# Two layers: SSD, causal attention, mixture of experts, selective scan, feed-forward

A Trainium2 kernel in Tile, and a series of changes to it. Each change is traced through the code, then its result is given.

The kernel walks 2048 tokens in four chunks of 512, first through `ssd`, `attention` and `experts`, then through `scan` and `feed`, keeping the residual in `xc`. Attention works in two passes for each group of four heads: `maxima` finds the row maxima, and `weighted` forms exponentials of transposed scores and sums the values weighted by them in `po`. Scores land in PSUM tag `b`, two banks for each of two slots, except the diagonal scores of `maxima`, which land in tag `a`; exponentials and the SSD tiles `ssd_r` and `ssd_m` share the four-slot tag `t1024`. Semaphores generated from each tile's reads and writes order the engines, and a slot passes on when its last accessor is done. The pools `consts`, `residual`, `small`, `weights0`, `keep0` and `work0` are open together in the first layer, and the Trainium skill's page "SBUF — State Buffer" gives about 208 KiB usable per partition.

## The inputs

The reference program's inputs, by name, type and shape:

~~~text
L0_attn_u: float32 [1, 2048, 128]
L0_attn_W_in: float32 [1064, 128]
L0_attn_conv_w: float32 [288, 1, 4]
L0_attn_conv_b: float32 [288]
L0_attn_dt_bias: float32 [8]
L0_attn_A_log: float32 [8]
L0_attn_D_param: float32 [8]
L0_attn_ln_gamma: float32 [256]
L0_attn_ln_beta: float32 [256]
L0_attn_W_gate: float32 [256, 256]
L0_attn_b_gate: float32 [256]
L0_attn_W_out: float32 [128, 512]
L0_ffn_ln1_w: float32 [128]
L0_ffn_ln1_b: float32 [128]
L0_ffn_ln2_w: float32 [128]
L0_ffn_ln2_b: float32 [128]
L0_ffn_Wqkv: float32 [128, 384]
L0_ffn_bqkv: float32 [384]
L0_ffn_Wo: float32 [128, 128]
L0_ffn_bo: float32 [128]
L0_ffn_gate_W: float32 [128, 8]
L0_ffn_fc1_w: float32 [8, 512, 128]
L0_ffn_fc1_b: float32 [8, 512]
L0_ffn_fc2_w: float32 [8, 128, 512]
L0_ffn_fc2_b: float32 [8, 128]
L1_attn_in_proj_w: float32 [128, 512]
L1_attn_in_proj_b: float32 [512]
L1_attn_conv_w: float32 [256, 1, 4]
L1_attn_conv_b: float32 [256]
L1_attn_x_proj_w: float32 [256, 288]
L1_attn_x_proj_b: float32 [288]
L1_attn_dt_proj_w: float32 [16, 256]
L1_attn_dt_proj_b: float32 [256]
L1_attn_D: float32 [256]
L1_attn_out_proj_w: float32 [256, 128]
L1_attn_out_proj_b: float32 [128]
L1_ffn_w1_w: float32 [512, 128]
L1_ffn_w1_s: float32 [512]
L1_ffn_w2_w: float32 [512, 128]
L1_ffn_w2_s: float32 [512]
L1_ffn_h1_w: float32 [512, 512]
L1_ffn_h1_s: float32 [512]
L1_ffn_h2_w: float32 [512, 512]
L1_ffn_h2_s: float32 [512]
L1_ffn_w3_w: float32 [128, 512]
L1_ffn_w3_s: float32 [128]
~~~

## The kernel

This version passes the check below.

~~~python
from contextlib import ExitStack
import numpy as np
import concourse.bacc as bacc
import concourse.bass as bass
import concourse.tile as tile
from concourse import mybir
from concourse._compat import with_exitstack
from concourse.bass_utils import run_bass_kernel_spmd
from concourse.masks import make_identity
F32 = mybir.dt.float32
AF = mybir.ActivationFunctionType
ALU = mybir.AluOpType
AX = mybir.AxisListType
P = 128
T = 2048
D = 128
C = 512
NC = T // C
NB = C // P
EPS = 1e-5
DI = 256
NH0, HD0, DS = 8, 32, 16
XBC = DI + 2 * DS
NH, HD = 16, 8
NG = 4
MASKED = -1e30
NE, FF = 8, 512
NF = FF // P
_COLS = [
    ("ln_gamma", 2), ("ln_beta", 2), ("b_gate", 2), ("ln1_w", 1), ("ln1_b", 1), ("ln2_w", 1), ("ln2_b", 1),
    ("bq", NG), ("bk", NG), ("fc1_b", NE * NF), ("fc2_b", NE), ("in_b", 4), ("conv_w", 8), ("conv_b", 2),
    ("bd_b", 1), ("u_b", 2), ("dt_b", 2), ("D", 2), ("w1_s", 4), ("w2_s", 4), ("h1_s", 4), ("h2_s", 4),
]
COL = {}
_n = 0
for _name, _w in _COLS:
    COL[_name] = (_n, _w)
    _n += _w
NCOL = _n
_ROWS = [
    ("conv_b", XBC), ("dt_bias", NH0), ("A_log", NH0), ("D_param", NH0),
    ("bv", D), ("bo", D), ("out_b", D), ("w3_s", D),
]
ROW = {}
_n = 0
for _name, _w in _ROWS:
    ROW[_name] = (_n, _w)
    _n += _w
NROW = _n
@with_exitstack
def two_layers(ctx: ExitStack, tc: tile.TileContext, a: dict, out: bass.AP):
    nc = tc.nc
    cp = ctx.enter_context(tc.tile_pool(name="consts", bufs=1))
    xp = ctx.enter_context(tc.tile_pool(name="residual", bufs=2))
    sp = ctx.enter_context(tc.tile_pool(name="small", bufs=2))
    ps = ctx.enter_context(tc.tile_pool(name="psum", bufs=2, space=bass.MemoryType.PSUM))
    def psum(tag, shape):
        return ps.tile(shape, F32, tag=tag, name=f"ps_{tag}")
    x_in = a["x"].rearrange("(c b p) d -> c p b d", b=NB, p=P)
    x_out = out.rearrange("(c b p) d -> c p b d", b=NB, p=P)
    xc = [xp.tile([P, NB, D], F32, tag=f"x{c}", name=f"x{c}", bufs=1) for c in range(NC)]
    nc.sync.dma_start(xc[0], x_in[0])
    cols = cp.tile([P, NCOL], F32, name="cols")
    rows = cp.tile([P, NROW], F32, name="rows")
    nc.scalar.dma_start(rows, a["rows"].partition_broadcast(P))
    nc.scalar.dma_start(cols, a["cols"])
    def load(pool, name, shape, pattern=None, **sizes):
        t = pool.tile(shape, F32, name=name)
        nc.sync.dma_start(t, a[name].rearrange(pattern, **sizes) if pattern else a[name])
        return t
    def col(name, i=0, n=P):
        at = COL[name][0] + i
        return cols[:n, at : at + 1]
    def row(name, n=P):
        at, w = ROW[name]
        return rows[:n, at : at + w]
    ident = cp.tile([P, P], F32, name="ident")
    make_identity(nc, ident)
    ones = cp.tile([P, P], F32, name="ones")
    nc.gpsimd.memset(ones, 1.0)
    eps = cp.tile([P, 1], F32, name="eps")
    nc.gpsimd.memset(eps, EPS)
    def select(t, pattern, base, mult, op, fill):
        nc.gpsimd.affine_select(out=t, in_=t, pattern=pattern, base=base, channel_multiplier=mult, compare_op=op, fill=fill)
    upto = cp.tile([P, P], F32, name="upto")
    nc.gpsimd.memset(upto, 1.0)
    select(upto, [[1, P]], 0, -1, ALU.is_ge, 0.0)
    after = cp.tile([P, P], F32, name="after")
    nc.gpsimd.memset(after, 1.0)
    select(after, [[-1, P]], 0, 1, ALU.is_gt, 0.0)
    cmask = cp.tile([P, C], F32, name="cmask")
    nc.gpsimd.memset(cmask, 0.0)
    select(cmask, [[-1, C]], C - P, 1, ALU.is_ge, MASKED)
    before8 = cp.tile([P, NE, NE], F32, name="before8")
    nc.gpsimd.memset(before8, 1.0)
    select(before8, [[1, NE], [-1, NE]], 0, 0, ALU.is_gt, 0.0)
    sel9 = ident.rearrange("p (j c) -> p j c", c=32)[:, :, 0 : HD + 1]
    def picks(pool, n):
        t = pool.tile([n, n, P], F32, name="pick")
        nc.gpsimd.memset(t, 0.0)
        select(t, [[-1, n], [0, P]], 0, 1, ALU.not_equal, 1.0)
        return t
    def layernorm(dst, src, width=D):
        st = sp.tile([P, NB, 6], F32, tag="st", name="st")
        mv = sp.tile([P, NB, 2], F32, tag="mv", name="mv")
        rs = sp.tile([P, NB], F32, tag="rs", name="rs")
        for b in range(NB):
            nc.vector.bn_stats(st[:, b, :], src[:, b, :])
            nc.vector.bn_aggr(mv[:, b, :], st[:, b, :])
        nc.scalar.activation(rs, mv[:, :, 1], AF.Sqrt, bias=eps)
        nc.vector.reciprocal(rs, rs)
        for b in range(NB):
            nc.vector.tensor_scalar(
                dst[:, b, :], src[:, b, :], mv[:, b, 0:1], rs[:, b : b + 1], ALU.subtract, ALU.mult
            )
    def transposed(src):
        pt = psum("a", [P, C])
        for b in range(NB):
            nc.tensor.transpose(pt[:, b * P : (b + 1) * P], src[:, b, :], ident)
        return pt
    def softplus(wk, dst, v, shape, tag):
        e = wk.tile(shape, F32, tag=f"{tag}_e", name=f"{tag}_e", bufs=1)
        u = wk.tile(shape, F32, tag=f"{tag}_u", name=f"{tag}_u", bufs=1)
        nc.scalar.activation(e, v, AF.Abs)
        nc.scalar.activation(e, e, AF.Exp, scale=-1.0)
        nc.vector.tensor_scalar(u, e, 1.0, None, ALU.add)
        nc.vector.scalar_tensor_tensor(e, u, -1.0, e, ALU.add, ALU.subtract)
        nc.scalar.activation(u, u, AF.Ln)
        nc.vector.tensor_tensor(u, u, e, ALU.subtract)
        nc.vector.scalar_tensor_tensor(dst, v, 0.0, u, ALU.max, ALU.add)
    with ExitStack() as layer:
        wp = layer.enter_context(tc.tile_pool(name="weights0", bufs=1))
        keep = layer.enter_context(tc.tile_pool(name="keep0", bufs=1))
        wk = layer.enter_context(tc.tile_pool(name="work0", bufs=2))
        a_row = wp.tile([P, NH0], F32, name="a_row")
        nc.scalar.activation(a_row, row("A_log"), AF.Exp)
        nc.vector.tensor_scalar(a_row, a_row, -1.0, None, ALU.mult)
        w_tap = wp.tile([P, 4, XBC], F32, name="w_tap")
        nc.scalar.dma_start(w_tap.rearrange("p k o -> p (k o)"), a["taps"].partition_broadcast(P))
        w_xbc = load(wp, "w_xbc", [P, XBC])
        nc.vector.tensor_tensor(w_tap, w_tap, w_xbc.unsqueeze(1).to_broadcast([P, 4, XBC]), ALU.mult)
        w_dt = load(wp, "w_dt", [P, NH0])
        w_zx = load(wp, "w_zx", [P, 2 * DI])
        w_gate = load(wp, "w_gate", [P, 2, DI], "(k p) o -> p k o", p=P)
        w_out = load(wp, "w_out", [P, 4, D], "(k p) o -> p k o", p=P)
        w_k = load(wp, "w_k", [P, NG, P], "p (g o) -> p g o", g=NG)
        w_q = load(wp, "w_q", [P, NG, P], "p (g o) -> p g o", g=NG)
        w_v = load(wp, "w_v", [P, D])
        w_o = load(wp, "w_o", [P, D])
        w_eg = load(wp, "w_eg", [P, NE])
        nc.sync.dma_start(xc[1], x_in[1])
        fc1 = load(wp, "fc1", [P, NE, FF], "e p f -> p e f")
        fc2 = load(wp, "fc2", [P, NE, NF, D], "e (k p) d -> p e k d", p=P)
        for c in range(2, NC):
            nc.sync.dma_start(xc[c], x_in[c])
        kT = keep.tile([P, NG, T], F32, name="kT")
        v0 = keep.tile([P, NH, 32], F32, name="v0")
        nc.gpsimd.memset(v0, 0.0)
        nc.gpsimd.memset(v0[:, :, HD : HD + 1], 1.0)
        vv = keep.tile([P, T // P - 1, NH, HD + 1], F32, name="vv")
        nc.gpsimd.memset(vv, 1.0)
        mpad = [keep.tile([P, NB, P], F32, tag=f"mpad{i}", name=f"mpad{i}") for i in range(2)]
        for t in mpad:
            nc.gpsimd.memset(t, 0.0)
        halo = keep.tile([P, 3], F32, name="halo")
        nc.gpsimd.memset(halo, 0.0)
        pick = picks(keep, NE)
        state = [None]
        def ssd(c):
            x = xc[c]
            xn = wk.tile([P, NB, D], F32, tag="xn", name="xn")
            layernorm(xn, x)
            pt = transposed(xn)
            nT = wk.tile([P, 3 + C], F32, tag="nT0", name="nT0", bufs=1)
            nc.vector.tensor_copy(nT[:, 0:3], halo)
            nc.scalar.copy(nT[:, 3:], pt)
            nc.vector.tensor_copy(halo, nT[:, C : C + 3])
            feat = wk.tile([P, 4, C], F32, tag="big", name="feat")
            for j in range(2):
                pz = psum("a", [P, C])
                nc.tensor.matmul(pz, w_zx[:, j * P : (j + 1) * P], nT[:, 3:], start=True, stop=True)
                px = psum("c", [P, C])
                nc.tensor.matmul(px, w_zx[:, DI + j * P : DI + (j + 1) * P], nT[:, 3:], start=True, stop=True)
                sz = wk.tile([P, C], F32, tag="t512", name="sz0")
                nc.scalar.activation(sz, pz, AF.Silu)
                nc.vector.tensor_tensor(feat[:, j, :], sz, px, ALU.mult)
            pd = psum("a", [P, NB, NH0])
            for b in range(NB):
                nc.tensor.matmul(pd[:, b, :], nT[:, 3 + b * P : 3 + (b + 1) * P], w_dt, start=True, stop=True)
            dtv = sp.tile([P, NB, NH0], F32, tag="dtv", name="dtv")
            dt = sp.tile([P, NB, NH0], F32, tag="dt", name="dt")
            da = sp.tile([P, NB, NH0], F32, tag="da", name="da")
            nc.vector.tensor_tensor(dtv, pd, row("dt_bias").unsqueeze(1).to_broadcast([P, NB, NH0]), ALU.add)
            softplus(wk, dt, dtv, [P, NB, NH0], "sp0")
            nc.vector.tensor_tensor(da, dt, a_row.unsqueeze(1).to_broadcast([P, NB, NH0]), ALU.mult)
            pe = psum("a", [P, 2, NB * NH0])
            daf = da.rearrange("p b h -> p (b h)")
            nc.tensor.matmul(pe[:, 0, :], upto, daf, start=True, stop=True)
            nc.tensor.matmul(pe[:, 1, :], ones, daf, start=True, stop=True)
            dec = sp.tile([P, 2, NB, NH0], F32, tag="dec", name="dec")
            nc.scalar.activation(dec.rearrange("p k b h -> p k (b h)"), pe, AF.Exp)
            y = wk.tile([P, NB, DI], F32, tag="y0", name="y0", bufs=1)
            hd = [P, NH0, HD0]
            for b in range(NB):
                pc = psum("a", [P, XBC])
                for k in range(4):
                    nc.tensor.matmul(pc, nT[:, b * P + k : (b + 1) * P + k], w_tap[:, k, :], start=k == 0, stop=False)
                nc.tensor.matmul(pc, ones[0:1, :], row("conv_b", 1), start=False, stop=True)
                xbc = wk.tile([P, XBC], F32, tag="xbc", name="xbc")
                nc.scalar.activation(xbc, pc, AF.Silu)
                xh = xbc[:, 0:DI].rearrange("p (h q) -> p h q", h=NH0)
                pb = psum("c", [DS, 2, P])
                for j in range(2):
                    nc.tensor.matmul(pb[:, j, :], xbc[:, DI + j * DS : DI + (j + 1) * DS], ident, start=True, stop=True)
                bcT = wk.tile([DS, 2, P], F32, tag="bcT", name="bcT")
                nc.vector.tensor_copy(bcT, pb)
                pcb = psum("c", [P, P])
                nc.tensor.matmul(pcb, bcT[:, 0, :], bcT[:, 1, :], start=True, stop=True)
                cb = wk.tile([P, P], F32, tag="cb", name="cb")
                nc.vector.tensor_tensor(cb, pcb, upto, ALU.mult)
                r = wk.tile([P, NH0, P], F32, tag="t1024", name="ssd_r", bufs=4)
                nc.gpsimd.tensor_tensor(
                    r,
                    da[:, b, :].unsqueeze(2).to_broadcast([P, NH0, P]),
                    upto.unsqueeze(1).to_broadcast([P, NH0, P]),
                    ALU.mult,
                )
                pr = psum("b", [P, 2, 4 * P])
                for j in range(2):
                    nc.tensor.matmul(
                        pr[:, j, :], after, r[:, 4 * j : 4 * j + 4, :].rearrange("p h t -> p (h t)"), start=True, stop=True
                    )
                m = wk.tile([P, NH0, P], F32, tag="t1024", name="ssd_m", bufs=4)
                nc.scalar.activation(m.rearrange("p h t -> p (h t)"), pr.rearrange("p j t -> p (j t)"), AF.Exp)
                wd = sp.tile([P, NH0], F32, tag="wd", name="wd")
                nc.vector.tensor_tensor(wd, dt[:, b, :], m[:, :, P - 1], ALU.mult)
                nc.vector.tensor_tensor(m, m, cb.unsqueeze(1).to_broadcast([P, NH0, P]), ALU.mult)
                xdt = wk.tile(hd, F32, tag="xdt", name="xdt")
                nc.gpsimd.tensor_tensor(xdt, xh, dt[:, b, :].unsqueeze(2).to_broadcast(hd), ALU.mult)
                xw = wk.tile(hd, F32, tag="xw", name="xw")
                nc.gpsimd.tensor_tensor(xw, xh, wd.unsqueeze(2).to_broadcast(hd), ALU.mult)
                xd = wk.tile(hd, F32, tag="xd", name="xd")
                nc.gpsimd.tensor_tensor(xd, xh, row("D_param").unsqueeze(2).to_broadcast(hd), ALU.mult)
                py = psum("c", hd)
                for h in range(NH0):
                    nc.tensor.matmul(py[:, h, :], m[:, h, :], xdt[:, h, :], start=True, stop=True)
                yb = y[:, b, :].rearrange("p (h q) -> p h q", h=NH0)
                nc.vector.tensor_tensor(yb, xd, py, ALU.add)
                old = state[0]
                if old is not None:
                    pi = psum("a", hd)
                    nc.tensor.matmul(
                        pi.rearrange("p h q -> p (h q)"), bcT[:, 1, :], old.rearrange("p h q -> p (h q)"), start=True, stop=True
                    )
                    yi = wk.tile(hd, F32, tag="yi", name="yi")
                    nc.vector.tensor_tensor(yi, pi, dec[:, 0, b, :].unsqueeze(2).to_broadcast(hd), ALU.mult)
                    nc.gpsimd.tensor_tensor(yb, yb, yi, ALU.add)
                pn = psum("a", [DS, NH0, HD0])
                nc.tensor.matmul(
                    pn.rearrange("p h q -> p (h q)"), xbc[:, DI : DI + DS], xw.rearrange("p h q -> p (h q)"), start=True, stop=True
                )
                new = sp.tile([DS, NH0, HD0], F32, tag="state", name="state")
                if old is None:
                    nc.vector.tensor_copy(new, pn)
                else:
                    nc.vector.tensor_tensor(
                        new, old, dec[:DS, 1, b, :].unsqueeze(2).to_broadcast([DS, NH0, HD0]), ALU.mult
                    )
                    nc.vector.tensor_tensor(new, new, pn, ALU.add)
                state[0] = new
            layernorm(y, y, DI)
            yT = feat[:, 2:4, :]
            for j in range(2):
                pt = transposed(y[:, :, j * P : (j + 1) * P])
                nc.vector.tensor_scalar(yT[:, j, :], pt, col("ln_gamma", j), col("ln_beta", j), ALU.mult, ALU.add)
            gates = []
            for j in range(2):
                pg = psum("a", [P, C])
                for k in range(2):
                    nc.tensor.matmul(pg, w_gate[:, k, j * P : (j + 1) * P], yT[:, k, :], start=k == 0, stop=k == 1)
                gates.append(wk.tile([P, C], F32, tag="t512", name="gate0"))
                nc.scalar.activation(gates[j], pg, AF.Sigmoid, bias=col("b_gate", j))
            for j in range(2):
                nc.gpsimd.tensor_tensor(yT[:, j, :], yT[:, j, :], gates[j], ALU.mult)
            po = psum("c", [P, NB, D])
            for b in range(NB):
                for k in range(4):
                    nc.tensor.matmul(po[:, b, :], feat[:, k, b * P : (b + 1) * P], w_out[:, k, :], start=k == 0, stop=k == 3)
            nc.vector.tensor_tensor(x, x, po, ALU.add)
        def attention(c):
            x = xc[c]
            xn = xp.tile([P, NB, D], F32, tag="xa", name="xa")
            layernorm(xn, x)
            nx = wk.tile([P, NB, D], F32, tag="xn", name="xn")
            layernorm(nx, xn)
            pt = transposed(nx)
            nT = wk.tile([P, C], F32, tag="nT", name="nT")
            nc.vector.tensor_scalar(nT, pt, col("ln1_w"), col("ln1_b"), ALU.mult, ALU.add)
            cs = slice(c * C, (c + 1) * C)
            qT = wk.tile([P, NG, C], F32, tag="big", name="qT")
            for g in range(NG):
                pk = psum("a", [P, C])
                nc.tensor.matmul(pk, w_k[:, g, :], nT, start=True, stop=True)
                nc.scalar.activation(kT[:, g, cs], pk, AF.Identity, bias=col("bk", g))
                pq = psum("c", [P, C])
                nc.tensor.matmul(pq, w_q[:, g, :], nT, start=True, stop=True)
                nc.vector.tensor_scalar(qT[:, g, :], pq, col("bq", g), None, ALU.add)
            for b in range(NB):
                pv = psum("c", [P, NH, HD])
                pvf = pv.rearrange("p h d -> p (h d)")
                nc.tensor.matmul(pvf, nT[:, b * P : (b + 1) * P], w_v, start=True, stop=False)
                nc.tensor.matmul(pvf, ones[0:1, :], row("bv", 1), start=False, stop=True)
                kb = c * NB + b
                nc.scalar.copy((v0 if kb == 0 else vv[:, kb - 1])[:, :, 0:HD], pv)
            att = wk.tile([P, NB, NG, 4, HD], F32, tag="att", name="att", bufs=1)
            def maxima(g):
                mp = mpad[g % 2]
                for r in range(NB):
                    w = (r + 1) * P
                    top = sp.tile([P, 4, c + 1], F32, tag="top", name="top", bufs=4)
                    def scores(dst, i, k0, n, r=r):
                        h = slice(32 * i, 32 * i + HD)
                        nc.tensor.matmul(
                            dst, qT[h, g, r * P : (r + 1) * P], kT[h, g, k0 : k0 + n], start=True, stop=True
                        )
                    for kc in range(c):
                        for i in range(0, 4, 2):
                            pss = psum("b", [P, 2, C])
                            for j in range(2):
                                scores(pss[:, j, :], i + j, kc * C, C)
                            nc.vector.tensor_reduce(top[:, i : i + 2, kc], pss, AX.X, ALU.max)
                    for i in range(4):
                        pss = psum("a", [P, C])
                        scores(pss[:, 0:w], i, c * C, w)
                        junk = wk.tile([P, C], F32, tag="junk", name="junk", bufs=1)
                        nc.vector.tensor_tensor_reduce(
                            junk[:, 0:w], pss[:, 0:w], cmask[:, C - w : C], 1.0, MASKED, ALU.add, ALU.max, top[:, i, c : c + 1]
                        )
                    nc.vector.tensor_reduce(
                        mp[:, r, :].rearrange("p (i q) -> p i q", i=4)[:, :, HD], top, AX.X, ALU.max, negate=True
                    )
                pm = transposed(mp)
                qm = wk.tile([P, C], F32, tag="qm", name="qm")
                nc.vector.tensor_tensor(qm, qT[:, g, :], pm, ALU.add)
                return qm
            def weighted(g, qm):
                nk = (c + 1) * NB
                po = psum("c", [P, C])
                for kb in range(nk):
                    r = max(kb - c * NB, 0)
                    q0 = r * P
                    for i in range(0, 4, 2):
                        pss = psum("b", [P, 2, C])
                        for j in range(2):
                            h = slice(32 * (i + j), 32 * (i + j) + HD + 1)
                            nc.tensor.matmul(
                                pss[:, j, q0:], kT[h, g, kb * P : (kb + 1) * P], qm[h, q0:], start=True, stop=True
                            )
                        pr = wk.tile([P, 2, C], F32, tag="t1024", name="probs", bufs=4)
                        nc.scalar.activation(pr[:, :, q0:], pss[:, :, q0:], AF.Exp, scale=float(1.0 / np.sqrt(np.float32(HD))))
                        if kb >= c * NB:
                            select(pr[:, :, q0 : q0 + P], [[0, 2], [1, P]], 0, -1, ALU.is_ge, 0.0)
                        for j in range(2):
                            h = 4 * g + i + j
                            v = v0[:, h, :] if kb == 0 else vv[:, kb - 1, h, :]
                            o = po[32 * (i + j) : 32 * (i + j) + v.shape[1], q0:]
                            nc.tensor.matmul(o, v, pr[:, j, q0:], start=kb == 0, stop=kb == nk - 1)
                os = wk.tile([P, C], F32, tag="t512", name="os")
                nc.vector.tensor_copy(os, po)
                pa = psum("a", [P, NB, 4, HD + 1])
                for b in range(NB):
                    nc.tensor.matmul(pa[:, b], os[:, b * P : (b + 1) * P], sel9, start=True, stop=True)
                rc = sp.tile([P, NB, 4], F32, tag="rc", name="rc")
                nc.vector.reciprocal(rc, pa[:, :, :, HD])
                nc.vector.tensor_tensor(
                    att[:, :, g], pa[:, :, :, 0:HD], rc.unsqueeze(3).to_broadcast([P, NB, 4, HD]), ALU.mult
                )
            qm = maxima(0)
            for g in range(NG):
                now = qm
                if g + 1 < NG:
                    qm = maxima(g + 1)
                weighted(g, now)
            pt = transposed(att.rearrange("p b g i d -> p b (g i d)"))
            aT = wk.tile([P, C], F32, tag="t512", name="aT")
            nc.vector.tensor_copy(aT, pt)
            po = psum("c", [P, NB, D])
            for b in range(NB):
                nc.tensor.matmul(po[:, b, :], aT[:, b * P : (b + 1) * P], w_o, start=True, stop=False)
                nc.tensor.matmul(po[:, b, :], ones[0:1, :], row("bo", 1), start=False, stop=True)
            nc.vector.tensor_tensor(xn, xn, po, ALU.add)
            nc.gpsimd.tensor_tensor(x, x, xn, ALU.add)
            return xn
        def experts(c, xa):
            x = xc[c]
            nx = wk.tile([P, NB, D], F32, tag="xn", name="xn")
            layernorm(nx, xa)
            pt = transposed(nx)
            nT = wk.tile([P, C], F32, tag="nT", name="nT")
            nc.vector.tensor_scalar(nT, pt, col("ln2_w"), col("ln2_b"), ALU.mult, ALU.add)
            pl = psum("a", [P, NB, NE])
            for b in range(NB):
                nc.tensor.matmul(pl[:, b, :], nT[:, b * P : (b + 1) * P], w_eg, start=True, stop=True)
            lg = sp.tile([P, NB, NE], F32, tag="lg", name="lg")
            nc.vector.tensor_copy(lg, pl)
            full = [P, NB, NE, NE]
            other = lg.unsqueeze(2).to_broadcast(full)
            own = lg.unsqueeze(3).to_broadcast(full)
            gt = sp.tile(full, F32, tag="gt", name="gt", bufs=1)
            eq = sp.tile(full, F32, tag="eq", name="eq", bufs=1)
            nc.vector.tensor_tensor(gt, other, own, ALU.is_gt)
            nc.vector.tensor_tensor(eq, other, own, ALU.is_equal)
            nc.vector.tensor_tensor(eq, eq, before8.unsqueeze(1).to_broadcast(full), ALU.mult)
            nc.vector.tensor_tensor(gt, gt, eq, ALU.add)
            rank = sp.tile([P, NB, NE], F32, tag="rank", name="rank")
            nc.vector.tensor_reduce(rank, gt, AX.X, ALU.add)
            top = sp.tile([P, NB], F32, tag="etop", name="etop")
            nc.vector.tensor_reduce(top, lg, AX.X, ALU.max)
            ge = sp.tile([P, NB, NE], F32, tag="ge", name="ge")
            nc.vector.tensor_tensor(ge, lg, top.unsqueeze(2).to_broadcast([P, NB, NE]), ALU.subtract)
            nc.scalar.activation(ge, ge, AF.Exp)
            nc.vector.scalar_tensor_tensor(ge, rank, 1.5, ge, ALU.is_lt, ALU.mult)
            nc.vector.tensor_reduce(top, ge, AX.X, ALU.add)
            nc.vector.reciprocal(top, top)
            nc.vector.tensor_tensor(ge, ge, top.unsqueeze(2).to_broadcast([P, NB, NE]), ALU.mult)
            pgt = psum("a", [NE, C])
            for b in range(NB):
                nc.tensor.matmul(pgt[:, b * P : (b + 1) * P], ge[:, b, :], ident, start=True, stop=True)
            gT = sp.tile([NE, C], F32, tag="gT", name="gT")
            nc.vector.tensor_copy(gT, pgt)
            acc = wk.tile([P, C], F32, tag="acc", name="acc", bufs=1)
            for e in range(NE):
                pg = psum("a", [P, C])
                nc.tensor.matmul(pg, pick[:NE, e, :], gT, start=True, stop=True)
                gb = wk.tile([P, C], F32, tag="t512", name="gb")
                nc.vector.tensor_copy(gb, pg)
                h = wk.tile([P, NF, C], F32, tag="big", name="h")
                for f in range(NF):
                    ph = psum("b", [P, C])
                    nc.tensor.matmul(ph, fc1[:, e, f * P : (f + 1) * P], nT, start=True, stop=True)
                    nc.scalar.activation(h[:, f, :], ph, AF.Gelu, bias=col("fc1_b", e * NF + f))
                py = psum("c", [P, C])
                for f in range(NF):
                    nc.tensor.matmul(py, fc2[:, e, f, :], h[:, f, :], start=f == 0, stop=f == NF - 1)
                dst = acc if e == 0 else wk.tile([P, C], F32, tag="ye", name="ye")
                nc.vector.scalar_tensor_tensor(dst, py, col("fc2_b", e), gb, ALU.add, ALU.mult)
                if e:
                    nc.gpsimd.tensor_tensor(acc, acc, dst, ALU.add)
            pt = psum("a", [P, NB, D])
            for b in range(NB):
                nc.tensor.transpose(pt[:, b, :], acc[:, b * P : (b + 1) * P], ident)
            nc.vector.tensor_tensor(x, x, pt, ALU.add)
        for c in range(NC):
            ssd(c)
            experts(c, attention(c))
    with ExitStack() as layer:
        wp = layer.enter_context(tc.tile_pool(name="weights1", bufs=1))
        keep = layer.enter_context(tc.tile_pool(name="keep1", bufs=1))
        wk = layer.enter_context(tc.tile_pool(name="work1", bufs=2))
        w_in1 = load(wp, "w_in1", [P, 4 * P])
        w_bd = load(wp, "w_bd", [P, 2, 2 * DS], "(k p) o -> p k o", p=P)
        w_u = load(wp, "w_u", [P, 2, DI], "(k p) o -> p k o", p=P)
        w_dt1 = load(wp, "w_dt1", [2 * DS, DI])
        w_out1 = load(wp, "w_out1", [P, 2, D], "(k p) o -> p k o", p=P)
        w1 = load(wp, "w1", [P, FF])
        w2 = load(wp, "w2", [P, FF])
        h1 = load(wp, "h1", [P, NF, FF], "(k p) o -> p k o", p=P)
        h2 = load(wp, "h2", [P, NF, FF], "(k p) o -> p k o", p=P)
        w3 = load(wp, "w3", [P, NF, D], "(k p) o -> p k o", p=P)
        halo = keep.tile([P, 2, 3], F32, name="halo")
        nc.gpsimd.memset(halo, 0.0)
        hlast = keep.tile([P, 2, DS], F32, name="hlast")
        nc.gpsimd.memset(hlast, 0.0)
        pick = picks(keep, DS)
        def scan(c):
            x = xc[c]
            nx = wk.tile([P, NB, D], F32, tag="xn", name="xn")
            layernorm(nx, x)
            pt = transposed(nx)
            nT = wk.tile([P, C], F32, tag="nT", name="nT")
            nc.vector.tensor_copy(nT, pt)
            two = [P, 2, C]
            xi = wk.tile([P, 2, 3 + C], F32, tag="xi", name="xi", bufs=1)
            sz = wk.tile(two, F32, tag="sz", name="sz", bufs=1)
            nc.vector.tensor_copy(xi[:, :, 0:3], halo)
            for j in range(4):
                pi = psum("a", [P, C])
                nc.tensor.matmul(pi, w_in1[:, j * P : (j + 1) * P], nT, start=True, stop=True)
                if j < 2:
                    nc.vector.tensor_scalar(xi[:, j, 3:], pi, col("in_b", j), None, ALU.add)
                else:
                    nc.scalar.activation(sz[:, j - 2, :], pi, AF.Silu, bias=col("in_b", j))
            nc.vector.tensor_copy(halo, xi[:, :, C : C + 3])
            xs = wk.tile(two, F32, tag="xs", name="xs", bufs=1)
            for j in range(2):
                nc.vector.tensor_scalar(xs[:, j, :], xi[:, j, 0:C], col("conv_w", 4 * j), None, ALU.mult)
                for k in range(1, 4):
                    nc.vector.scalar_tensor_tensor(
                        xs[:, j, :], xi[:, j, k : k + C], col("conv_w", 4 * j + k), xs[:, j, :], ALU.mult, ALU.add
                    )
                nc.scalar.activation(xs[:, j, :], xs[:, j, :], AF.Silu, bias=col("conv_b", j))
            pb = psum("a", [2 * DS, C])
            for k in range(2):
                nc.tensor.matmul(pb, w_bd[:, k, :], xs[:, k, :], start=k == 0, stop=k == 1)
            bd = wk.tile([2 * DS, C], F32, tag="bd", name="bd")
            nc.vector.tensor_scalar(bd, pb, col("bd_b", 0, 2 * DS), None, ALU.add)
            u = wk.tile(two, F32, tag="u", name="u", bufs=1)
            dl = wk.tile(two, F32, tag="dl", name="dl", bufs=1)
            dv = wk.tile(two, F32, tag="y0", name="dv", bufs=1)
            for j in range(2):
                pu = psum("a", [P, C])
                for k in range(2):
                    nc.tensor.matmul(pu, w_u[:, k, j * P : (j + 1) * P], xs[:, k, :], start=k == 0, stop=k == 1)
                nc.scalar.activation(u[:, j, :], pu, AF.Identity, bias=col("u_b", j))
                pd = psum("c", [P, C])
                nc.tensor.matmul(pd, w_dt1[:, j * P : (j + 1) * P], bd, start=True, stop=True)
                nc.vector.tensor_scalar(dv[:, j, :], pd, col("dt_b", j), None, ALU.add)
            softplus(wk, dl, dv, two, "sp1")
            du = wk.tile(two, F32, tag="yT", name="du", bufs=1)
            nc.vector.tensor_tensor(du, dl, u, ALU.mult)
            py = [psum("c", [P, C]) for _ in range(2)]
            for n in range(DS):
                pbn = psum("a", [P, C])
                nc.tensor.matmul(pbn, pick[:, n, :], bd[:DS, :], start=True, stop=True)
                da = wk.tile(two, F32, tag="da1", name="da1")
                nc.scalar.activation(da, dl, AF.Exp, scale=-float(n + 1))
                db = wk.tile(two, F32, tag="db1", name="db1")
                nc.vector.tensor_tensor(db, du, pbn.unsqueeze(1).to_broadcast(two), ALU.mult)
                hs = wk.tile(two, F32, tag="hs", name="hs")
                for j in range(2):
                    nc.vector.tensor_tensor_scan(
                        hs[:, j, :], da[:, j, :], db[:, j, :], hlast[:, j, n : n + 1], ALU.mult, ALU.add
                    )
                    nc.tensor.matmul(py[j], ident, hs[:, j, :], start=n == 0, stop=n == DS - 1)
                if c + 1 < NC:
                    nc.gpsimd.tensor_copy(hlast[:, :, n], hs[:, :, C - 1])
            for j in range(2):
                nc.vector.scalar_tensor_tensor(u[:, j, :], u[:, j, :], col("D", j), py[j], ALU.mult, ALU.add)
            nc.gpsimd.tensor_tensor(u, u, sz, ALU.mult)
            po = psum("c", [P, NB, D])
            for b in range(NB):
                for k in range(2):
                    nc.tensor.matmul(po[:, b, :], u[:, k, b * P : (b + 1) * P], w_out1[:, k, :], start=k == 0, stop=False)
                nc.tensor.matmul(po[:, b, :], ones[0:1, :], row("out_b", 1), start=False, stop=True)
            nc.vector.tensor_tensor(x, x, po, ALU.add)
        def feed(c):
            x = xc[c]
            nx = wk.tile([P, NB, D], F32, tag="xn", name="xn")
            layernorm(nx, x)
            pt = transposed(nx)
            nT = wk.tile([P, C], F32, tag="nT", name="nT")
            nc.vector.tensor_copy(nT, pt)
            h = wk.tile([P, NF, C], F32, tag="big", name="h")
            for f in range(NF):
                p1 = psum("a", [P, C])
                nc.tensor.matmul(p1, w1[:, f * P : (f + 1) * P], nT, start=True, stop=True)
                p2 = psum("c", [P, C])
                nc.tensor.matmul(p2, w2[:, f * P : (f + 1) * P], nT, start=True, stop=True)
                s = wk.tile([P, C], F32, tag="t512", name="s")
                nc.scalar.activation(s, p1, AF.Silu, scale=col("w1_s", f))
                nc.vector.scalar_tensor_tensor(h[:, f, :], p2, col("w2_s", f), s, ALU.mult, ALU.mult)
            for w, scale in ((h1, "h1_s"), (h2, "h2_s")):
                g = wk.tile([P, NF, C], F32, tag="big", name="g")
                for f in range(NF):
                    ph = psum("b", [P, C])
                    for k in range(NF):
                        nc.tensor.matmul(ph, w[:, k, f * P : (f + 1) * P], h[:, k, :], start=k == 0, stop=k == NF - 1)
                    nc.scalar.activation(g[:, f, :], ph, AF.Gelu, scale=col(scale, f))
                h = g
            po = psum("c", [P, NB, D])
            for b in range(NB):
                for k in range(NF):
                    nc.tensor.matmul(po[:, b, :], h[:, k, b * P : (b + 1) * P], w3[:, k, :], start=k == 0, stop=k == NF - 1)
            res = wk.tile([P, NB, D], F32, tag="xn", name="res")
            nc.vector.tensor_tensor(res, po, row("w3_s").unsqueeze(1).to_broadcast([P, NB, D]), ALU.mult)
            nc.gpsimd.tensor_tensor(res, res, x, ALU.add)
            nc.sync.dma_start(x_out[c], res)
        for c in range(NC):
            scan(c)
            feed(c)
def _layout(L0_attn_u, **w):
    f = np.float32
    def cols(v):
        return np.asarray(v).reshape(-1, P).T
    def padded(v):
        v = np.asarray(v)
        o = np.zeros((*v.shape[:-1], NG, 4, 32), f)
        o[..., :HD] = v.reshape(*v.shape[:-1], NG, 4, HD)
        return o.reshape(*v.shape[:-1], NG, P)
    w = {k: np.asarray(v) for k, v in w.items()}
    W_in = w["L0_attn_W_in"]
    Wqkv, bqkv = w["L0_ffn_Wqkv"], w["L0_ffn_bqkv"]
    bk = padded(bqkv[D : 2 * D]).reshape(NG, 4, 32)
    bk[:, :, HD] = 1.0
    x_proj, x_b = w["L1_attn_x_proj_w"], w["L1_attn_x_proj_b"]
    order = np.r_[DS : 2 * DS, 0:DS]
    bd_b = np.zeros((P, 1), f)
    bd_b[: 2 * DS, 0] = x_b[order]
    w_dt1 = np.zeros((2 * DS, DI), f)
    w_dt1[DS:] = w["L1_attn_dt_proj_w"]
    col = {
        "ln_gamma": cols(w["L0_attn_ln_gamma"]),
        "ln_beta": cols(w["L0_attn_ln_beta"]),
        "b_gate": cols(w["L0_attn_b_gate"]),
        "ln1_w": cols(w["L0_ffn_ln1_w"]),
        "ln1_b": cols(w["L0_ffn_ln1_b"]),
        "ln2_w": cols(w["L0_ffn_ln2_w"]),
        "ln2_b": cols(w["L0_ffn_ln2_b"]),
        "bq": padded(bqkv[:D]).T,
        "bk": bk.reshape(NG, P).T,
        "fc1_b": cols(w["L0_ffn_fc1_b"]),
        "fc2_b": cols(w["L0_ffn_fc2_b"]),
        "in_b": cols(w["L1_attn_in_proj_b"]),
        "conv_w": w["L1_attn_conv_w"].reshape(2, P, 4).transpose(1, 0, 2).reshape(P, 8),
        "conv_b": cols(w["L1_attn_conv_b"]),
        "bd_b": bd_b,
        "u_b": cols(x_b[2 * DS :]),
        "dt_b": cols(w["L1_attn_dt_proj_b"]),
        "D": cols(w["L1_attn_D"]),
        "w1_s": cols(w["L1_ffn_w1_s"]),
        "w2_s": cols(w["L1_ffn_w2_s"]),
        "h1_s": cols(w["L1_ffn_h1_s"]),
        "h2_s": cols(w["L1_ffn_h2_s"]),
    }
    row = {
        "conv_b": w["L0_attn_conv_b"],
        "dt_bias": w["L0_attn_dt_bias"],
        "A_log": w["L0_attn_A_log"],
        "D_param": w["L0_attn_D_param"],
        "bv": bqkv[2 * D :],
        "bo": w["L0_ffn_bo"],
        "out_b": w["L1_attn_out_proj_b"],
        "w3_s": w["L1_ffn_w3_s"],
    }
    return {
        "x": np.asarray(L0_attn_u).reshape(T, D),
        "cols": np.concatenate([col[n] for n, _ in _COLS], 1),
        "rows": np.concatenate([row[n] for n, _ in _ROWS]),
        "taps": w["L0_attn_conv_w"].reshape(XBC, 4).T.reshape(-1),
        "w_xbc": W_in[3 * DI : 3 * DI + XBC].T,
        "w_dt": W_in[3 * DI + XBC :].T,
        "w_zx": W_in[: 2 * DI].T,
        "w_gate": w["L0_attn_W_gate"].T,
        "w_out": w["L0_attn_W_out"].T,
        "w_q": padded(Wqkv[:, :D]).reshape(D, NG * P),
        "w_k": padded(Wqkv[:, D : 2 * D]).reshape(D, NG * P),
        "w_v": Wqkv[:, 2 * D :],
        "w_o": w["L0_ffn_Wo"],
        "w_eg": w["L0_ffn_gate_W"],
        "fc1": w["L0_ffn_fc1_w"].transpose(0, 2, 1),
        "fc2": w["L0_ffn_fc2_w"].transpose(0, 2, 1),
        "w_in1": w["L1_attn_in_proj_w"],
        "w_bd": x_proj[:, order],
        "w_u": x_proj[:, 2 * DS :],
        "w_dt1": w_dt1,
        "w_out1": w["L1_attn_out_proj_w"],
        "w1": w["L1_ffn_w1_w"].T,
        "w2": w["L1_ffn_w2_w"].T,
        "h1": w["L1_ffn_h1_w"].T,
        "h2": w["L1_ffn_h2_w"].T,
        "w3": w["L1_ffn_w3_w"].T,
    }
def kernel(**inputs):
    nc = bacc.Bacc("TRN2", target_bir_lowering=False, num_devices=1)
    arrays, aps = {}, {}
    for name, v in _layout(**inputs).items():
        v = np.ascontiguousarray(v)
        arrays[f"in_{name}"] = v
        aps[name] = nc.dram_tensor(f"in_{name}", v.shape, mybir.dt.from_np(v.dtype), kind="ExternalInput").ap()
    out = nc.dram_tensor("out_x", (T, D), F32, kind="ExternalOutput").ap()
    with tile.TileContext(nc) as tc:
        two_layers(tc, aps, out)
    r = run_bass_kernel_spmd(nc, [arrays], core_ids=[0])
    return r.results[0]["out_x"].reshape(1, T, D)
~~~

## The check

Each version is built for the chip and then run in the instruction-level simulator with its race detector on. The run must end, and the outputs must be finite and agree with the reference within bounds. A version can fail by a data race (a PSUM bank conflict among them), a semaphore race, a deadlock, NaN or inf, wrong values, a read of memory that it has not written, or a refusal by the build. The simulator fills memory that was never written with NaN and refuses most reads of bytes that still belong to an earlier tile. Tile gives a tile its slot at its first write; tiles of one tag take their slots in the order in which the code first writes them, while other ready work may be reordered; a deadlock over slots is found when the kernel is built.

## Change 1, to the kernel above

~~~diff
--- before.py
+++ after.py
@@ -8,6 +8,7 @@
 from concourse.bass_utils import run_bass_kernel_spmd
 from concourse.masks import make_identity
 F32 = mybir.dt.float32
+BF16 = mybir.dt.bfloat16
 AF = mybir.ActivationFunctionType
 ALU = mybir.AluOpType
 AX = mybir.AxisListType
@@ -88,9 +89,14 @@
     after = cp.tile([P, P], F32, name="after")
     nc.gpsimd.memset(after, 1.0)
     select(after, [[-1, P]], 0, 1, ALU.is_gt, 0.0)
-    cmask = cp.tile([P, C], F32, name="cmask")
-    nc.gpsimd.memset(cmask, 0.0)
-    select(cmask, [[-1, C]], C - P, 1, ALU.is_ge, MASKED)
+    ident16 = cp.tile([P, P], BF16, name="ident16")
+    nc.vector.tensor_copy(ident16, ident)
+    mask_qk = cp.tile([P, P], BF16, name="mask_qk")
+    nc.gpsimd.memset(mask_qk, 0.0)
+    select(mask_qk, [[-1, P]], 0, 1, ALU.is_ge, MASKED)
+    mask_kq = cp.tile([P, P], BF16, name="mask_kq")
+    nc.gpsimd.memset(mask_kq, 0.0)
+    select(mask_kq, [[1, P]], 0, -1, ALU.is_ge, MASKED)
     before8 = cp.tile([P, NE, NE], F32, name="before8")
     nc.gpsimd.memset(before8, 1.0)
     select(before8, [[1, NE], [-1, NE]], 0, 0, ALU.is_gt, 0.0)
@@ -318,24 +324,24 @@
                 for r in range(NB):
                     w = (r + 1) * P
                     top = sp.tile([P, 4, c + 1], F32, tag="top", name="top", bufs=4)
-                    def scores(dst, i, k0, n, r=r):
-                        h = slice(32 * i, 32 * i + HD)
-                        nc.tensor.matmul(
-                            dst, qT[h, g, r * P : (r + 1) * P], kT[h, g, k0 : k0 + n], start=True, stop=True
-                        )
-                    for kc in range(c):
+                    for kc in range(c + 1):
+                        diag = kc == c
+                        n = w if diag else C
                         for i in range(0, 4, 2):
                             pss = psum("b", [P, 2, C])
                             for j in range(2):
-                                scores(pss[:, j, :], i + j, kc * C, C)
-                            nc.vector.tensor_reduce(top[:, i : i + 2, kc], pss, AX.X, ALU.max)
-                    for i in range(4):
-                        pss = psum("a", [P, C])
-                        scores(pss[:, 0:w], i, c * C, w)
-                        junk = wk.tile([P, C], F32, tag="junk", name="junk", bufs=1)
-                        nc.vector.tensor_tensor_reduce(
-                            junk[:, 0:w], pss[:, 0:w], cmask[:, C - w : C], 1.0, MASKED, ALU.add, ALU.max, top[:, i, c : c + 1]
-                        )
+                                h = slice(32 * (i + j), 32 * (i + j) + HD)
+                                nc.tensor.matmul(
+                                    pss[:, j, 0:n],
+                                    qT[h, g, w - P : w],
+                                    kT[h, g, kc * C : kc * C + n],
+                                    start=True,
+                                    stop=not diag,
+                                )
+                            if diag:
+                                for j in range(2):
+                                    nc.tensor.matmul(pss[:, j, w - P : w], ident16, mask_qk, start=False, stop=True)
+                            nc.vector.tensor_reduce(top[:, i : i + 2, kc], pss[:, :, 0:n], AX.X, ALU.max)
                     nc.vector.tensor_reduce(
                         mp[:, r, :].rearrange("p (i q) -> p i q", i=4)[:, :, HD], top, AX.X, ALU.max, negate=True
                     )
@@ -347,19 +353,20 @@
                 nk = (c + 1) * NB
                 po = psum("c", [P, C])
                 for kb in range(nk):
-                    r = max(kb - c * NB, 0)
-                    q0 = r * P
+                    diag = kb >= c * NB
+                    q0 = (kb - c * NB) * P if diag else 0
                     for i in range(0, 4, 2):
                         pss = psum("b", [P, 2, C])
                         for j in range(2):
                             h = slice(32 * (i + j), 32 * (i + j) + HD + 1)
                             nc.tensor.matmul(
-                                pss[:, j, q0:], kT[h, g, kb * P : (kb + 1) * P], qm[h, q0:], start=True, stop=True
+                                pss[:, j, q0:], kT[h, g, kb * P : (kb + 1) * P], qm[h, q0:], start=True, stop=not diag
                             )
+                        if diag:
+                            for j in range(2):
+                                nc.tensor.matmul(pss[:, j, q0 : q0 + P], ident16, mask_kq, start=False, stop=True)
                         pr = wk.tile([P, 2, C], F32, tag="t1024", name="probs", bufs=4)
                         nc.scalar.activation(pr[:, :, q0:], pss[:, :, q0:], AF.Exp, scale=float(1.0 / np.sqrt(np.float32(HD))))
-                        if kb >= c * NB:
-                            select(pr[:, :, q0 : q0 + P], [[0, 2], [1, P]], 0, -1, ALU.is_ge, 0.0)
                         for j in range(2):
                             h = 4 * g + i + j
                             v = v0[:, h, :] if kb == 0 else vv[:, kb - 1, h, :]
~~~

The change applies the causal mask in PSUM, adding `mask_qk` or `mask_kq` to the diagonal scores through a bf16 `ident16` matmul, in place of `cmask` and the `select` on `pr`. Two things are to be checked: whether each mask has its fill on the future keys in its block's orientation, and whether every column of `pss` that is read holds its finished sum, inside and outside the masked block.

In `maxima` the stationary operand is `qT[h, g, w - P : w]`, so partitions are queries and columns are keys. `select(mask_qk, [[-1, P]], 0, 1, ALU.is_ge, MASKED)` keeps 0 where p - k >= 0 and fills where k > p. In `weighted` the stationary operand is `kT`, so partitions are keys, and `select(mask_kq, [[1, P]], 0, -1, ALU.is_ge, MASKED)` fills where the query lies below p. `ident16` is its own transpose and the fill is finite, so each mask arrives unturned, on the future keys.

Each `pss[:, j]` is 512 fp32, one 2 KiB bank, so `start=True` for j = 1 leaves the other bank alone. The score matmul writes `0:n` or `q0:`; the `start=False` matmul adds to 128 of those columns. The Trainium skill's page "PSUM — Partial Sum Buffer" states that matmuls complete in program order and that `last_mm` has no observable effect. Columns outside the block are therefore finished by their one matmul. `tensor_reduce` reads `0:n` and `Exp` reads `q0:`, exactly the written spans, and scores near -1e30 give exponentials of 0.

Verdict: it passes the check.

Result: the version passed the check.

## Change 2, on top of change 1

~~~diff
--- before.py
+++ after.py
@@ -360,13 +360,12 @@
                         for j in range(2):
                             h = slice(32 * (i + j), 32 * (i + j) + HD + 1)
                             nc.tensor.matmul(
-                                pss[:, j, q0:], kT[h, g, kb * P : (kb + 1) * P], qm[h, q0:], start=True, stop=not diag
+                                pss[:, j, q0:], kT[h, g, kb * P : (kb + 1) * P], qm[h, q0:], start=True, stop=True
                             )
-                        if diag:
-                            for j in range(2):
-                                nc.tensor.matmul(pss[:, j, q0 : q0 + P], ident16, mask_kq, start=False, stop=True)
                         pr = wk.tile([P, 2, C], F32, tag="t1024", name="probs", bufs=4)
                         nc.scalar.activation(pr[:, :, q0:], pss[:, :, q0:], AF.Exp, scale=float(1.0 / np.sqrt(np.float32(HD))))
+                        if kb >= c * NB:
+                            select(pr[:, :, q0 : q0 + P], [[0, 2], [1, P]], 0, -1, ALU.is_ge, 0.0)
                         for j in range(2):
                             h = 4 * g + i + j
                             v = v0[:, h, :] if kb == 0 else vv[:, kb - 1, h, :]
~~~

The change takes the `mask_kq` matmul out of `weighted` and again zeroes the diagonal block of `pr` with `select` after the exponential, while `maxima` keeps `mask_qk`. Two things are to be checked: whether every future-key entry of `pr`, whatever `Exp` produced there, is zero before the matmul into `po`, and whether `mask_kq` may stay written with no reader.

`Exp` writes `pr[:, :, q0:]` from scores that one `start=True` matmul per bank has written over the same columns. On a diagonal block, key p and query f count from the same token, kb * 128. `select(pr[:, :, q0 : q0 + P], [[0, 2], [1, P]], 0, -1, ALU.is_ge, 0.0)` keeps f - p >= 0 and fills the rest, in both halves. The fill replaces an entry, as where the same call turns a zeroed `mask_qk` into `MASKED`. Columns past q0 + 128 hold later queries, and columns below q0 are never read. For kb < c * NB all keys are past. `select` rewrites the tile that the matmuls into `po` read, so the generated semaphores order `Exp`, `select` and matmul.

`mask_kq` is 128 bf16 values, 256 bytes per partition, in the one-slot pool `consts` under its own name. A memset and a `select` write it. No later instruction waits for its value and no other tile asks for its slot, so it stays idle. Of the two masks `maxima` reads only `mask_qk`, which keeps its own writers.

Verdict: it passes the check.

Result: the version passed the check.

## Change 3, to the kernel above

~~~diff
--- before.py
+++ after.py
@@ -218,7 +218,7 @@
                 nc.tensor.matmul(pcb, bcT[:, 0, :], bcT[:, 1, :], start=True, stop=True)
                 cb = wk.tile([P, P], F32, tag="cb", name="cb")
                 nc.vector.tensor_tensor(cb, pcb, upto, ALU.mult)
-                r = wk.tile([P, NH0, P], F32, tag="t1024", name="ssd_r", bufs=4)
+                r = wk.tile([P, NH0, P], F32, tag="ssd_r", name="ssd_r", bufs=1)
                 nc.gpsimd.tensor_tensor(
                     r,
                     da[:, b, :].unsqueeze(2).to_broadcast([P, NH0, P]),
@@ -230,7 +230,7 @@
                     nc.tensor.matmul(
                         pr[:, j, :], after, r[:, 4 * j : 4 * j + 4, :].rearrange("p h t -> p (h t)"), start=True, stop=True
                     )
-                m = wk.tile([P, NH0, P], F32, tag="t1024", name="ssd_m", bufs=4)
+                m = wk.tile([P, NH0, P], F32, tag="ssd_m", name="ssd_m", bufs=1)
                 nc.scalar.activation(m.rearrange("p h t -> p (h t)"), pr.rearrange("p j t -> p (j t)"), AF.Exp)
                 wd = sp.tile([P, NH0], F32, tag="wd", name="wd")
                 nc.vector.tensor_tensor(wd, dt[:, b, :], m[:, :, P - 1], ALU.mult)
~~~

The change moves `ssd_r` and `ssd_m` out of the four-slot tag `t1024` into single-slot tags of their own, leaving `t1024` to `probs`. Two things are to be checked: whether all readers of `r` and `m` in one block can finish before the next block's first write to that slot, and whether `work0` with the two added slots fits in SBUF beside the other open pools.

`r` is written by one `nc.gpsimd.tensor_tensor` and read by the two matmuls against `after`. `m` is written by `Exp`, read for `wd`, multiplied in place by `cb`, and read by eight matmuls into `py`. All of these stand in the code before the next block's write to the same slot, and none needs a tile of the next block. Each single slot therefore turns over without a circle.

For the fit, `probs` still asks for `t1024` with `bufs=4`, so that tag stays at 4 x 4,096 = 16,384 bytes per partition. `big` takes 16,384. `xn`, `t512`, `nT`, `qm` and `ye` take 20,480; `att`, `junk` and `acc` 6,144; `y0` 4,096; `xdt`, `xw`, `xd` and `yi` 8,192; `xbc`, `bcT`, `cb`, `nT0` and the softplus pair 7,712. That is 79,392, and the two new slots make 87,584.

`consts` holds 8,064, `residual` 12,288, `small` 11,072, `weights0` 49,888 and `keep0` 51,680, together 132,992. Of about 208 KiB, about 80,000 bytes remain, so `work0` cannot be placed.

Verdict: the build refuses it.

Result: the version was refused by the build.

~~~text
ValueError: Not enough space for pool "work0" with 85.53125 kb per partition, max_allocated=0 in MemoryType.SB. There was 77.96875 kb per partition left
  Pool allocated at kernel.py:134
  line 672, in kernel: two_layers(tc, aps, out)
~~~

## Change 4, on top of change 2

~~~diff
--- before.py
+++ after.py
@@ -362,7 +362,7 @@
                             nc.tensor.matmul(
                                 pss[:, j, q0:], kT[h, g, kb * P : (kb + 1) * P], qm[h, q0:], start=True, stop=True
                             )
-                        pr = wk.tile([P, 2, C], F32, tag="t1024", name="probs", bufs=4)
+                        pr = wk.tile([P, 2, C], F32, tag="probs", name="probs", bufs=3)
                         nc.scalar.activation(pr[:, :, q0:], pss[:, :, q0:], AF.Exp, scale=float(1.0 / np.sqrt(np.float32(HD))))
                         if kb >= c * NB:
                             select(pr[:, :, q0 : q0 + P], [[0, 2], [1, P]], 0, -1, ALU.is_ge, 0.0)
~~~

The change gives `probs` its own tag with three slots, while `ssd_r` and `ssd_m` stay in the four-slot tag `t1024`. Two things are to be checked: whether the pools open during the first layer fit in SBUF with three more slots in `work0`, and whether three slots let each `pr` stay live through its `select` and both matmuls into `po` before reuse.

`ssd_r` and `ssd_m` still declare `t1024` with `bufs=4`, 4 x 4,096 = 16,384 bytes per partition. `probs` holds 2 x 512 fp32, so three slots add 12,288. The other `work0` tags are `big` 16,384; `xn`, `t512`, `nT`, `qm` and `ye` 20,480; `att` and `acc` 4,096; `y0` 4,096; `xdt`, `xw`, `xd` and `yi` 8,192; `xbc`, `bcT`, `cb`, `nT0` and the softplus pair 7,712. The sum is 89,632 bytes.

Beside it, `consts` with the three bf16 tiles holds 6,784, `residual` 12,288, `small` 11,072, `weights0` 49,888 and `keep0` 51,680, together 131,712. Of the usable space, about 208 KiB or about 212,800 bytes, about 81,100 remain. `work0` exceeds that by some 8,500 bytes.

Each `pr` is written by `Exp`, rewritten by `select` on diagonal blocks, and read by two matmuls into `po`. The fourth write waits for the first tile's two matmuls, which stand earlier in the code and need no later `pr`. Three slots would turn over, but the pool that holds them has no room, and the build stops there.

Verdict: the build refuses it.

Result: the version was refused by the build.

~~~text
ValueError: Not enough space for pool "work0" with 87.53125 kb per partition, max_allocated=0 in MemoryType.SB. There was 79.21875 kb per partition left
  Pool allocated at kernel.py:140
  line 678, in kernel: two_layers(tc, aps, out)
~~~

## Change 5, to the kernel above

~~~diff
--- before.py
+++ after.py
@@ -230,7 +230,7 @@
                     nc.tensor.matmul(
                         pr[:, j, :], after, r[:, 4 * j : 4 * j + 4, :].rearrange("p h t -> p (h t)"), start=True, stop=True
                     )
-                m = wk.tile([P, NH0, P], F32, tag="t1024", name="ssd_m", bufs=4)
+                m = wk.tile([P, NH0, P], F32, tag="ssd_m", name="ssd_m", bufs=1)
                 nc.scalar.activation(m.rearrange("p h t -> p (h t)"), pr.rearrange("p j t -> p (j t)"), AF.Exp)
                 wd = sp.tile([P, NH0], F32, tag="wd", name="wd")
                 nc.vector.tensor_tensor(wd, dt[:, b, :], m[:, :, P - 1], ALU.mult)
@@ -356,7 +356,7 @@
                             nc.tensor.matmul(
                                 pss[:, j, q0:], kT[h, g, kb * P : (kb + 1) * P], qm[h, q0:], start=True, stop=True
                             )
-                        pr = wk.tile([P, 2, C], F32, tag="t1024", name="probs", bufs=4)
+                        pr = wk.tile([P, 2, C], F32, tag="probs", name="probs", bufs=3)
                         nc.scalar.activation(pr[:, :, q0:], pss[:, :, q0:], AF.Exp, scale=float(1.0 / np.sqrt(np.float32(HD))))
                         if kb >= c * NB:
                             select(pr[:, :, q0 : q0 + P], [[0, 2], [1, P]], 0, -1, ALU.is_ge, 0.0)
~~~

The change gives `ssd_m` a single-slot tag and `probs` a three-slot tag, leaving `ssd_r` alone in the four-slot tag `t1024`. Two things are to be checked: whether the one `ssd_m` slot is free of every reader of `m` when the next block's `Exp` writes it, and whether the total of the three tags fits in SBUF with the other first-layer pools.

`Exp` writes `m`; then `wd` reads its last column, the multiply by `cb` rewrites it in place, and eight matmuls into `py` read it. All precede the next block's `Exp` in the code and need nothing from that block. That `Exp` waits for them and proceeds, so the one `ssd_m` slot is free when it is written.

For the fit, each of the three tags holds 1,024 fp32, 4,096 bytes per partition. `ssd_r` alone keeps `t1024` at four slots, 16,384; `ssd_m` adds 4,096 and `probs` 12,288, together 32,768. The remaining `work0` tags are `big` 16,384; `xn`, `t512`, `nT`, `qm` and `ye` 20,480; `att`, `junk` and `acc` 6,144; `y0` 4,096; `xdt`, `xw`, `xd` and `yi` 8,192; `xbc`, `bcT`, `cb`, `nT0` and the softplus pair 7,712. The pool comes to 95,776 bytes.

`consts` 8,064, `residual` 12,288, `small` 11,072, `weights0` 49,888 and `keep0` 51,680 take 132,992 of the usable bytes, about 212,800. About 80,000 bytes are left, so `work0` is over by more than 15,000 and the kernel does not build.

Verdict: the build refuses it.

Result: the version was refused by the build.

~~~text
ValueError: Not enough space for pool "work0" with 93.53125 kb per partition, max_allocated=0 in MemoryType.SB. There was 77.96875 kb per partition left
  Pool allocated at kernel.py:134
  line 672, in kernel: two_layers(tc, aps, out)
~~~
